# A change to a kernel

A Trainium2 kernel in raw Bass. Each change is traced through the code before it is run; then its result is given, and at the end why.

## The inputs

From the reference program:

~~~python
kernel_name = 'mk_decoder_postln_d1_seqx_r4_2f5ab5'
~~~

The reference program's inputs, by name, type and shape:

~~~text
x: float32 [8, 256, 256]
ctx_1024: float32 [8, 256, 256]
L0_attn_Wq: float32 [256, 256]
L0_attn_Wk: float32 [256, 256]
L0_attn_Wv: float32 [256, 256]
L0_attn_Wf: float32 [256, 256]
L0_attn_g_norm_w: float32 [64]
L0_attn_Wo: float32 [256, 256]
L0_xattn_W_Q: float32 [16, 256, 16]
L0_xattn_W_K: float32 [16, 256, 16]
L0_xattn_W_V: float32 [16, 256, 16]
L0_xattn_g_w: float32 [256, 256]
L0_xattn_g_b: float32 [256]
L0_xattn_out_w: float32 [256, 256]
L0_xattn_out_b: float32 [256]
L0_ffn_w1: float32 [256, 1024]
L0_ffn_b1: float32 [1024]
L0_ffn_w2: float32 [1024, 256]
L0_ffn_b2: float32 [256]
~~~

## The kernel

This version passes the check below. Parts that the changes do not touch are left out, as marked.

~~~python
import numpy as np
import concourse.bass as bass
from concourse import mybir
from concourse.alu_op_type import AluOpType as ALU
F32, F32R = mybir.dt.float32, mybir.dt.float32r
ACT = mybir.ActivationFunctionType
AX = mybir.AxisListType
B, T, D = 8, 256, 256
P = 128
NC = T // P
KK = D // P
HA, MA = 4, 64
HB, EB = 16, 16
F = 1024
NF = F // P
TT = 512
NT = B * T // TT
EPS = 1e-5
BIG = 1e30
PACK = T * KK
def decoder_kernel(nc, x_tok, x_feat, c_feat, wq, wk, wv, wf, gcol, wo, rq, rk, rv, gw, gb, ow, ob,
                   w1, b1, w2, b2, ident, mask, decay_w, rope, parity, state_mask, out):
    place = {}
    def sb(name, shape):
        place[name] = (nc.sbuf_base + 31) // 32 * 32
        return nc.alloc_sbuf_tensor(name, shape, F32)
    def over(name, shape, dtype, at, start=0):
        return nc.alloc_sbuf_tensor_at(name, shape, dtype, offset=place[at] + 4 * start)
    def sem(name):
        return nc.alloc_semaphore(name)
    def halves(ap):
        return ap.rearrange("p (c d) -> p c d", c=NC)
    W2 = sb("W2", [P, NF, D])
    Wq, Wk, Wv, Wf = (W2[:, 2 * n:2 * n + 2, :] for n in range(4))
    def split_weight(name, at, start=0):
        return (nc.alloc_sbuf_tensor(name + "h", [P, KK, D], F32R), over(name + "l", [P, KK, D], F32R, at, start))
    Wo, Gcol = sb("Wo", [P, KK, D]), sb("Gcol", [P, 1])
    RQ, RK, RV, GW, OW = (sb(n, [P, KK, D]) for n in ("RQ", "RK", "RV", "GW", "OW"))
    Wq2, Wk2, Wv2 = (split_weight(w, "W2", n * PACK) for n, w in enumerate(("Wq", "Wk", "Wv")))
    Wo2, RQ2, RK2, RV2, GW2, OW2 = (split_weight(w, w) for w in ("Wo", "RQ", "RK", "RV", "GW", "OW"))
    GB, OB, B2 = sb("GB", [P, D]), sb("OB", [P, D]), sb("B2", [P, D])
# ... lines 42 to 54 left out
    def split_tile(name, at=None):
        lower = over(name + "l", [P, KK, T], F32R, at) if at else nc.alloc_sbuf_tensor(name + "l", [P, KK, T], F32R)
        return nc.alloc_sbuf_tensor(name + "h", [P, KK, T], F32R), lower
    xTp, thq, thk = sb("xTp", [P, KK, T]), sb("thq", [P, PACK]), sb("thk", [P, PACK])
    xTp2 = split_tile("xTp", "xTp")
    kTs, qTs, vs = sb("kTs", [P, PACK]), sb("qTs", [P, PACK]), sb("vs", [P, PACK])
    work_a = sb("work_a", [P, 12 * PACK])
# ... lines 62 to 67 left out
    PT = Sm
    Hv = sb("Hv", [P, D])
    osq = lg
    on, onT = pa, split_tile("onT")
# ... lines 72 to 74 left out
    cT2 = split_tile("cT", "cT")
    x1b, x1T = sb("x1b", [P, NC, D]), split_tile("x1T")
    work_c = sb("work_c", [P, 10 * PACK])
    qc, qs, kc, ks = (work_c[:, n * PACK:(n + 1) * PACK] for n in range(4))
    qx, kx, vb = qc, kc, sb("vb", [P, D])
    Vp = work_b[:, 4 * PACK:].rearrange("p (a w) -> p a w", a=NC * KK)
    gz, gt = sb("gz", [P, PACK]), sb("gt", [P, PACK])
    gate = gt
    qxT = sb("qxT", [P, KK, P])
    qxP = work_c[:, 4 * PACK:6 * PACK].rearrange("p (g c a t) -> p g c a t", g=KK, c=NC, a=2)
    kxT = work_c[:, 6 * PACK:7 * PACK].rearrange("p (g c t) -> p g c t", g=KK, c=NC)
    St = sb("St", [P, KK, P])
    NR = 8
    RS = 3
    Sb = work_c[:, 7 * PACK:10 * PACK].rearrange("p (n x) -> p n x", n=RS)
    rsq = gz
    rvar, rr = sb("rvar", [P, NC * HB]), sb("rr", [P, NC * HB])
    rnm, rgT = sb("rnm", [P, PACK]), split_tile("rgT")
    rg = rnm
    yB, x2 = x1b, sb("x2", [P, NC, D])
    xT = [halves(qc), halves(qs)]
    az = kc, ks
    bnB, mvB, rsB = sb("bnB", [P, NC, 6]), sb("mvB", [P, NC, 2]), sb("rsB", [P, NC])
    W1 = sb("W1", [P, KK, F])
    W1h, W2h = over("W1h", [P, KK, F], F32R, "work_a"), over("W2h", [P, NF, D], F32R, "work_a", 4 * PACK)
    W1l, W2l = over("W1l", [P, KK, F], F32R, "W1"), over("W2l", [P, NF, D], F32R, "W2")
    x2Th, x2Tl = over("x2Th", [P, B, PACK], F32R, "work_b"), over("x2Tl", [P, B, PACK], F32R, "f_all")
    HR = 4
    hid = over("hid", [P, HR, TT], F32, "work_a", 8 * PACK)
    hidh, hidl = (over(name, [P, HR, TT], F32R, "work_c", n * HR * TT) for n, name in enumerate(("hidh", "hidl")))
    x2b = over("x2b", [P, 4, D], F32, "work_c", 8 * PACK)
    yF, xo = (over(name, [P, 4, D], F32, "work_b", (B + 2 * n) * PACK) for n, name in enumerate(("yF", "xo")))
    bnF, mvF, rsF = sb("bnF", [P, 4, 6]), sb("mvF", [P, 4, 2]), sb("rsF", [P, 4])
    bank = [nc.alloc_psum_tensor(f"bank{n}", [P, 512], F32) for n in range(8)]
    s_w_loop0, s_w_qkv, s_w_a, s_w_b, s_w_f = sem("w_loop0"), sem("w_qkv"), sem("w_a"), sem("w_b"), sem("w_f")
    s_xT = [sem("xT_even"), sem("xT_odd")]
    s_xTp = sem("xTp_in")
    s_xres, s_cT, s_out = sem("xres_in"), sem("cT_in"), sem("out_stored")
    s_half, s_wo, s_rvm, s_rv = sem("half"), sem("wo_scaled"), sem("rv_mean"), sem("rv_centred")
    s_pwh, s_pwl = sem("weights_upper"), sem("weights_lower")
    s_xph, s_xpl, s_cTh, s_cTl = sem("xTp_upper"), sem("xTp_lower"), sem("cT_upper"), sem("cT_lower")
    s_onTh, s_x1Th, s_rgTh = sem("onT_upper"), sem("x1T_upper"), sem("rgT_upper")
    s_Vp0 = sem("value_windows_cleared")
    s_qp, s_kp, s_vp, s_zp = sem("q_psum"), sem("k_psum"), sem("v_psum"), sem("z_psum")
    s_thq, s_thk, s_v, s_az, s_e = sem("q_tanh"), sem("k_tanh"), sem("v_kept"), sem("z_abs"), sem("z_exp")
    s_q, s_k, s_mz, s_ln, s_f = sem("q_kept"), sem("k_kept"), sem("z_min"), sem("z_ln"), sem("f_kept")
    s_ex, s_sg = sem("gate_exp"), sem("slot_gain")
    s_Ep, s_E01p, s_eq, s_ek, s_ex01 = sem("E_psum"), sem("E01_psum"), sem("e_query"), sem("e_key"), sem("e_next")
    s_kb, s_kb01 = sem("key_gain"), sem("key_gain_next")
    s_Sp, s_Sm = sem("S_psum"), sem("S_masked")
    s_kbTp, s_kbT = sem("kbT_psum"), sem("kbT")
    s_Lp, s_lg, s_mx, s_lc, s_pe = sem("L_psum"), sem("logits"), sem("logit_max"), sem("logits_shifted"), sem("p_exp")
    s_Z, s_zz, s_pa, s_paTp, s_paT = sem("p_sum"), sem("p_sum_sq"), sem("p_decayed"), sem("paT_psum"), sem("paT")
    s_PTp, s_PT, s_Hvp, s_Hv = sem("PT_psum"), sem("PT_masked"), sem("Hv_psum"), sem("Hv")
    s_Op, s_osq, s_ms, s_rn0, s_rn, s_on = sem("O_psum"), sem("O_sq"), sem("O_ms"), sem("rn_var"), sem("rn"), sem("O_normed")
    s_onTp, s_onT, s_Yp, s_yA = sem("onT_psum"), sem("onT"), sem("Y_psum"), sem("yA")
    s_bnA, s_mvA, s_rsA, s_x1 = sem("bnA"), sem("mvA"), sem("rsA"), sem("x1")
    s_va, s_zz2 = sem("varA_eps"), sem("Z2_eps")
    s_x1b, s_x1Tp, s_x1T = sem("x1_plus_bias"), sem("x1T_psum"), sem("x1T")
    s_bqp, s_bkp, s_bvp, s_bgp = sem("bq_psum"), sem("bk_psum"), sem("bv_psum"), sem("bg_psum")
    s_qcs, s_kcs, s_qx, s_kx, s_vb = sem("q_rope_parts"), sem("k_rope_parts"), sem("q_roped"), sem("k_roped"), sem("bv")
    s_gz, s_gt, s_gate = sem("gate_z"), sem("gate_tanh"), sem("gate")
    s_qxTp, s_kxTp, s_qxT, s_qxP, s_kxT = sem("qxT_psum"), sem("kxT_psum"), sem("qxT"), sem("qxP"), sem("kxT")
    s_Stp, s_St = sem("state_psum"), sem("state")
    s_Sbp, s_Sb, s_ret = sem("ret_scores_psum"), sem("ret_scores"), sem("ret_group_summed")
    s_rsq, s_rvar, s_rr0, s_rr, s_rnm, s_rg = sem("ret_sq"), sem("ret_var"), sem("ret_var_eps"), sem("ret_rstd"), sem("ret_normed"), sem("ret_gated")
    s_rgTp, s_rgT, s_Y2p, s_yB = sem("rgT_psum"), sem("rgT"), sem("Y2_psum"), sem("yB")
    s_bnB, s_mvB, s_rsB, s_x2, s_x2k = sem("bnB"), sem("mvB"), sem("rsB"), sem("x2"), sem("x2_kept")
    s_vb2 = sem("varB_eps")
# ... lines 144 to 150 left out
    def logit_bank(n):
        return bank[(7, 4)[n % 2]]
    def heads(ap, h):
        return ap.rearrange("p (g e) -> p g e", g=NC * h)
    def per_head(stat, h, e):
        return stat.unsqueeze(2).to_broadcast([P, NC * h, e])
    def after(eng, semaphore, count):
        if not isinstance(count, int) or count > 0:
            eng.wait_ge(semaphore, count)
    def rows(count):
        return min(count, B) if isinstance(count, int) else count
    def quarters(ap, n):
        return ap.rearrange("p (h t) -> p h t", h=n)
    mask_two = Mask.ap().rearrange("p a t -> p (a t)").unsqueeze(1).to_broadcast([P, 2, 2 * P])
    causal_two = Mask[:, 0, :].unsqueeze(1).to_broadcast([P, 2, P])
    causal_four = Mask[:, 0, :].unsqueeze(1).to_broadcast([P, 4, P])
    def wide(b, c, hh):
        o = c * D + hh * MA
        return bank[b][:, o:o + P]
    def used(b):
        return bank[b].ap().rearrange("p (q m) -> p q m", q=4)[:, :, 0:MA]
    def packed(ap):
        return ap.rearrange("p (q m) -> p q m", q=4)
    def both_chunks(row_bias):
        return row_bias.unsqueeze(1).to_broadcast([P, NC, D])
    def swapped(ap):
        return ap.rearrange("p (n two) -> p n two", two=2)[:, :, ::-1]
    block = nc.Block()
    with block:
        @block.sync
        def _(sp):
            sp.dma_start(Wf, wf).then_inc(s_w_loop0, 16)
            def load_xT(n):
                if n >= 2:
                    sp.wait_ge(s_zp, n - 1)
                sp.dma_start(xT[n % 2][:], x_feat[n]).then_inc(s_xT[n % 2], 16)
            load_xT(0)
            load_xT(1)
            sp.dma_start(xTp[:], x_feat[0]).then_inc(s_xTp, 16)
            for w, src in ((Wv, wv), (Wq, wq), (Wk, wk)):
                sp.dma_start(w, src).then_inc(s_w_qkv, 16)
            load_xT(2)
            load_xT(3)
            for w, src in ((DecayW, decay_w), (Mask, mask), (Ident, ident), (Wo, wo), (Gcol, gcol)):
                sp.dma_start(w[:], src).then_inc(s_w_a, 16)
            sp.dma_start(xres[:], x_tok[0]).then_inc(s_xres, 16)
            sp.dma_start(cT[:], c_feat[0]).then_inc(s_cT, 16)
            sp.wait_ge(s_kp, 1)
            sp.dma_start(xTp[:], x_feat[1]).then_inc(s_xTp, 16)
            for w, src in ((RV, rv), (OW, ow), (RQ, rq), (RK, rk), (GW, gw), (GB, gb), (OB, ob),
                           (Rope, rope), (Parity, parity), (StateMask, state_mask)):
                sp.dma_start(w[:], src).then_inc(s_w_b, 16)
            for n in range(4, B):
                load_xT(n)
            for w, src in ((W1, w1), (B1, b1), (B2, b2)):
                sp.dma_start(w[:], src).then_inc(s_w_f, 16)
            def load_rows(i):
                sp.wait_ge(s_kp, i)
                sp.dma_start(xTp[:], x_feat[i]).then_inc(s_xTp, 16)
                sp.wait_ge(s_yA, i - 1)
                sp.dma_start(xres[:], x_tok[i - 1]).then_inc(s_xres, 16)
                sp.wait_ge(s_bvp, i - 1)
                sp.dma_start(cT[:], c_feat[i - 1]).then_inc(s_cT, 16)
            with sp.Fori(2, B) as i:
                load_rows(i)
            sp.wait_ge(s_yA, B - 1)
            sp.dma_start(xres[:], x_tok[B - 1]).then_inc(s_xres, 16)
            sp.wait_ge(s_bvp, B - 1)
            sp.dma_start(cT[:], c_feat[B - 1]).then_inc(s_cT, 16)
            sp.wait_ge(s_kp, B)
            sp.dma_start(W2[:], w2).then_inc(s_w_f, 16)
            with sp.Fori(0, NT) as n:
                sp.wait_ge(s_xo, 4 * n + 4)
                sp.dma_start(out[n], xo[:]).then_inc(s_out, 16)
            sp.wait_ge(s_out, 16 * NT)
        @block.tensor
        def _(pe):
            mm, tr = nc.tensor.matmul, nc.tensor.transpose
            def forget(n):
                pe.wait_ge(s_xT[n % 2], 16 * (n // 2 + 1))
                if n >= 2:
                    pe.wait_ge(s_mz, n - 1)
                    pe.wait_ge(s_az, n - 1)
                for c in range(NC):
                    for kk in range(KK):
                        last = mm(logit_bank(n)[:, c * D:(c + 1) * D], xT[n % 2][:, kk, c * P:(c + 1) * P], Wf[:, kk, :],
                                  start=kk == 0, stop=kk == KK - 1)
                last.then_inc(s_zp, 1)
            pe.wait_ge(s_w_loop0, 16)
            forget(0)
            forget(1)
            def three_passes(a, b):
                return [(u, w, kk) for kk in range(KK) for u, w in ((a[0], b[0]), (a[0], b[1]), (a[1], b[0]))]
            def p_v(i):
                pe.wait_ge(s_xpl, i + 1)
                after(pe, s_Sb, NR * (i - 2) + 6)
                project(bank[6], xTp2, Wv2, s_vp)
            def p_qk(i, b, w, done, n):
                after(pe, s_Sb, NR * (i - 2) + n)
                for g in range(KK):
                    for m, (w_part, x_part, kk) in enumerate(three_passes(w, xTp2)):
                        last = mm(bank[b][:, g * T:(g + 1) * T], w_part[:, kk, g * P:(g + 1) * P], x_part[:, kk, :],
                                  start=m == 0, stop=m == 3 * KK - 1)
                last.then_inc(done, 1)
            def a_decay(i):
                pe.wait_ge(s_f, i + 1)
                after(pe, s_on, 2 * i)
                mm(bank[0][:, 0:D], DecayW[:, 0, :], f_all[:, i, 0:D], start=True, stop=True)
                mm(bank[0][:, D:2 * D], DecayW[:, 0, :], f_all[:, i, D:2 * D], start=True, stop=True).then_inc(s_Ep, 1)
                mm(bank[1][:, 0:D], DecayW[:, 1, :], f_all[:, i, 0:D], start=True, stop=False)
                mm(bank[1][:, 0:D], DecayW[:, 2, :], f_all[:, i, D:2 * D], start=False, stop=True).then_inc(s_E01p, 1)
            def a_scores(i):
                pe.wait_ge(s_k, i + 1)
                pe.wait_ge(s_q, i + 1)
                after(pe, s_onT, i)
                after(pe, s_yA, i)
                for g in range(KK):
                    for hh in range(2):
                        r = slice(64 * hh, 64 * hh + 64)
                        last = mm(bank[2 + hh][:, g * T:(g + 1) * T], kTs[r, g * T:g * T + P], qTs[r, g * T:(g + 1) * T],
                                  start=True, stop=True)
                last.then_inc(s_Sp, 1)
                pe.wait_ge(s_ek, i + 1)
                pe.wait_ge(s_ex01, i + 1)
                for g in range(KK):
                    for hh in range(2):
                        r = slice(64 * hh, 64 * hh + 64)
                        last = mm(bank[hh][:, g * P:(g + 1) * P], kTs[r, g * T + P:(g + 1) * T],
                                  qTs[r, g * T + P:(g + 1) * T], start=True, stop=True)
                last.then_inc(s_Sp, 1)
            def transposes(dst, src, ready, count, done, chunk_major=True):
                pe.wait_ge(ready, count)
                for g in range(KK):
                    for c in range(NC):
                        o = (g * NC + c) * P
                        i = c * D + g * P if chunk_major else o
                        last = tr(dst[:, o:o + P], src[:, i:i + P], Ident[:])
                last.then_inc(done, 1)
            def a_kbT(i):
                pe.wait_ge(s_Sm, 4 * i + 4)
                transposes(bank[0], kb, s_kb, i + 1, s_kbTp)
# ... lines 292 to 302 left out
            def a_paT(i):
                after(pe, s_kxT, i)
                transposes(bank[1], pa, s_pa, i + 1, s_paTp, chunk_major=False)
            def a_weights(i):
# ... lines 307 to 313 left out
                last.then_inc(s_PTp, 1)
            def a_state(i):
                pe.wait_ge(s_kbT, i + 1)
                pe.wait_ge(s_v, i + 1)
                for g in range(KK):
                    last = mm(bank[0][:, g * P:(g + 1) * P], kb01[:, g * P:(g + 1) * P], vs[:, g * P:(g + 1) * P],
                              start=True, stop=True)
                last.then_inc(s_Hvp, 1)
# ... lines 322 to 333 left out
            def project(dst, srcT, w, done):
                for c in range(NC):
                    for m, (x_part, w_part, kk) in enumerate(three_passes(srcT, w)):
                        last = mm(dst[:, c * D:(c + 1) * D], x_part[:, kk, c * P:(c + 1) * P], w_part[:, kk, :],
                                  start=m == 0, stop=m == 3 * KK - 1)
                last.then_inc(done, 1)
            def a_onT(i):
                transposes(bank[2], on, s_on, 2 * i + 2, s_onTp, chunk_major=False)
            def a_project(i):
                pe.wait_ge(s_onT, i + 1)
                pe.wait_ge(s_pwl, 4)
                project(bank[3], onT, Wo2, s_Yp)
            def b_k(i):
                pe.wait_ge(s_cTl, i + 1)
                pe.wait_ge(s_v, rows(i + 2))
                project(bank[6], cT2, RK2, s_bkp)
            def b_x1T(i):
                pe.wait_ge(s_k, rows(i + 2))
                transposes(bank[5], x1.ap().rearrange("p c d -> p (c d)"), s_x1, NC * (i + 1), s_x1Tp)
            def b_qg(i):
                pe.wait_ge(s_x1T, i + 1)
                project(bank[5], x1T, RQ2, s_bqp)
                pe.wait_ge(s_kcs, i + 1)
                project(bank[6], x1T, GW2, s_bgp)
            def b_v(i):
                after(pe, s_rnm, i)
                project(bank[7], cT2, RV2, s_bvp)
            def b_kxT(i):
                transposes(bank[1], kx, s_kx, i + 1, s_kxTp)
            def b_qxT(i):
                transposes(bank[5], qx, s_qx, i + 1, s_qxTp)
            def b_state(i):
                pe.wait_ge(s_vb, i + 1)
                for g in range(KK):
                    last = mm(bank[7][:, g * P:(g + 1) * P], kx[:, g * P:(g + 1) * P], vb[:, g * P:(g + 1) * P],
                              start=True, stop=True)
                last.then_inc(s_Stp, 1)
# ... lines 371 to 383 left out
            def b_sum(i, n):
                c, j = n // 4, n % 4
                pe.wait_ge(s_Sb, NR * i + n + 1)
                if n == 0:
                    pe.wait_ge(s_St, i + 1)
                    for g in range(KK):
                        mm(bank[7][:, D + g * P:D + (g + 1) * P], qxT[:, g, :], St[:, g, :], start=g == 0, stop=False,
                           skip_group_check=True)
                for g in range(KK):
                    for par in range(2):
                        h = 2 * j + par
                        last = mm(bank[7][:, c * D + g * P:c * D + (g + 1) * P],
                                  Sb[:, n % RS, (2 * g + par) * P:(2 * g + par + 1) * P],
                                  Vp[:, c * KK + g, h * P:(h + 1) * P], start=False, stop=True, skip_group_check=True)
                last.then_inc(s_ret, 1)
            def b_rgT(i, b=4):
                pe.wait_ge(s_q, rows(i + 3))
                transposes(bank[b], rg, s_rg, i + 1, s_rgTp)
            def b_project(i, b=4):
                pe.wait_ge(s_rgT, i + 1)
                project(bank[b], rgT, OW2, s_Y2p)
            def b_x2T(i, b=0):
                pe.wait_ge(s_Hv, rows(i + 3))
                transposes(bank[b], x2.ap().rearrange("p c d -> p (c d)"), s_x2, NC * (i + 1), s_x2Tp)
            def step(p, a, b, c, gates=False):
                if a is not None:
                    a_decay(a)
                    a_scores(a)
                if gates:
                    forget(2)
                if b is not None:
                    b_x1T(b)
                    b_k(b)
                if a is not None:
                    a_kbT(a)
                if gates:
                    forget(3)
                if a is not None:
                    a_logits(a)
                if gates:
                    forget(4)
                    forget(5)
                if b is not None:
                    b_kxT(b)
                if c is not None:
                    b_rgT(c)
                if b is not None:
                    b_qg(b)
                    b_v(b)
                if c is not None:
                    b_project(c)
                if b is not None:
                    b_qxT(b)
                if a is not None:
                    a_state(a)
                if b is not None:
                    b_state(b)
                if a is not None:
                    a_paT(a)
                if b is not None:
                    for n in range(RS):
                        b_scores(b, n)
                    b_sum(b, 0)
                    b_scores(b, 3)
                if c is not None:
                    b_x2T(c)
                if a is not None:
                    a_weights(a)
                if gates:
                    forget(6)
                if b is not None:
                    b_sum(b, 1)
                    b_scores(b, 4)
                    b_sum(b, 2)
                if a is not None:
                    a_out(a)
                if b is not None:
                    b_scores(b, 5)
                    b_sum(b, 3)
                    b_scores(b, 6)
                    b_sum(b, 4)
                    b_scores(b, 7)
                    b_sum(b, 5)
                if gates:
                    forget(7)
                    pe.wait_ge(s_mz, B)
                    pe.wait_ge(s_az, B)
                if p is not None:
                    p_v(p)
                if a is not None:
                    a_onT(a)
                if b is not None:
                    b_sum(b, 6)
                if p is not None:
                    p_qk(p, 4, Wq2, s_qp, 7)
                if a is not None:
                    a_project(a)
                if b is not None:
                    b_sum(b, 7)
                if p is not None:
                    p_qk(p, 5, Wk2, s_kp, 8)
            pe.wait_ge(s_az, 2)
            pe.wait_ge(s_mz, 2)
            pe.wait_ge(s_pwl, 3)
            step(0, None, None, None)
            pe.wait_ge(s_w_a, 5 * 16)
            step(1, 0, None, None, gates=True)
            pe.wait_ge(s_pwl, 9)
            step(2, 1, 0, None)
            with pe.Fori(3, B) as i:
                step(i, i - 1, i - 2, i - 3)
            step(None, B - 1, B - 2, B - 3)
            step(None, None, B - 1, B - 2)
            xh, xl = (x.rearrange("p (n r) x -> p n r x", r=2) for x in (x2Th, x2Tl))
            def ffn_up(n, f):
                passes = [(w, x, kk) for kk in range(KK) for w, x in ((W1h, xh), (W1h, xl), (W1l, xh))]
                for m, (w, x, kk) in enumerate(passes):
                    last = mm(bank[f % HR].ap().rearrange("p (r t) -> p r t", r=2), w[:, kk, f * P:(f + 1) * P],
                              x[:, n, :, kk * T:(kk + 1) * T],
                              start=m == 0, stop=m == len(passes) - 1)
                last.then_inc(s_hp, 1)
            def ffn_down(n, f):
                pe.wait_ge(s_hl, NF * n + f + 1)
                if f == 0:
                    after(pe, s_yF, 4 * n)
                for t in range(4):
                    for m, (h, w) in enumerate(((hidh, W2h), (hidh, W2l), (hidl, W2h))):
                        last = mm(bank[4 + t // 2][:, (t % 2) * D:(t % 2 + 1) * D], h[:, f % HR, t * P:(t + 1) * P], w[:, f, :],
                                  start=f == 0 and t % 2 == 0 and m == 0, stop=f == NF - 1 and m == 2, skip_group_check=True)
                last.then_inc(s_hused, 1)
            def ffn(n, last_row=None):
                pe.wait_ge(s_xl, 2 * n + 2)
                for f in range(3):
                    ffn_up(n, f)
                for f in range(NF):
                    if f + 3 < NF:
                        if f + 3 >= 4:
                            pe.wait_ge(s_h, NF * n + f)
                        ffn_up(n, f + 3)
                    ffn_down(n, f)
                    if last_row is not None and f == 2:
                        b_rgT(last_row, 6)
                    if last_row is not None and f == 4:
                        b_project(last_row, 6)
                    if last_row is not None and f == 7:
                        b_x2T(last_row, 7)
            pe.wait_ge(s_wl, 2)
            pe.wait_ge(s_x2T, B - 1)
            ffn(0, last_row=B - 1)
            with pe.Fori(1, NT) as n:
                ffn(n)
        @block.scalar
        def _(act):
            activation = nc.scalar.activation
            def split_upper(dst, src, done):
                activation(dst, src, ACT.Copy).then_inc(done, 1)
            def forget(n):
                act.wait_ge(s_zp, n + 1)
                if n >= 2:
                    act.wait_ge(s_e, n - 1)
                activation(az[n % 2], logit_bank(n)[:], ACT.Abs).then_inc(s_az, 1)
                act.wait_ge(s_az, n + 1)
                activation(e_all[:, n, :], az[n % 2], ACT.Exp, scale=-1.0).then_inc(s_e, 1)
            def forget_ln(n0, n1):
                act.wait_ge(s_e, n1)
                activation(e_all[:, n0:n1, :], e_all[:, n0:n1, :], ACT.Ln, bias=1.0).then_inc(s_ln, n1 - n0)
            forget(0)
            forget(1)
            forget_ln(0, 2)
            act.wait_ge(s_w_qkv, 3 * 16)
            for w2, w in ((Wv2, Wv), (Wq2, Wq), (Wk2, Wk)):
                split_upper(w2[0][:], w, s_pwh)
            act.wait_ge(s_xTp, 16)
            split_upper(xTp2[0][:], xTp[:], s_xph)
            def split_c(i):
                act.wait_ge(s_cT, 16 * (i + 1))
                split_upper(cT2[0][:], cT[:], s_cTh)
            def p_split(i):
                if isinstance(i, int) and i == 0:
                    return
                act.wait_ge(s_xTp, 16 * (i + 1))
                split_upper(xTp2[0][:], xTp[:], s_xph)
            def p_v(i):
                act.wait_ge(s_vp, i + 1)
                after(act, s_Op, i)
                activation(vs[:], bank[6][:], ACT.Copy).then_inc(s_v, 1)
            def p_tanh(i, b, ready, th, done, used_by):
                act.wait_ge(ready, i + 1)
                after(act, used_by, i)
                activation(th[:], bank[b][:], ACT.Tanh, scale=0.5).then_inc(done, 1)
            def a_gains(i):
                act.wait_ge(s_f, i + 1)
                after(act, s_kb, i)
                after(act, s_kb01, i)
                activation(ex[:], f_all[:, i, :], ACT.Exp, scale=0.125).then_inc(s_ex, 1)
                act.wait_ge(s_Ep, i + 1)
                after(act, s_pa, i)
                activation(eq.rearrange("p (g c x) -> p c g x", g=KK, c=NC),
                           bank[0].ap().rearrange("p (c g x) -> p c g x", g=KK, c=NC), ACT.Exp).then_inc(s_eq, 1)
                activation(ek[:], bank[0][:], ACT.Exp, scale=-1.0).then_inc(s_ek, 1)
                act.wait_ge(s_E01p, i + 1)
                activation(ex01[:], bank[1][:, 0:D], ACT.Exp).then_inc(s_ex01, 1)
            def a_kbT(i):
                act.wait_ge(s_kbTp, i + 1)
                after(act, s_PTp, i)
                activation(kbT.rearrange("p g c t -> p (g c t)"), bank[0][:], ACT.Copy).then_inc(s_kbT, 1)
            def a_exp(i):
                act.wait_ge(s_lc, i + 1)
                after(act, s_onTp, i)
                activation(pe_x[:], lg[:], ACT.Exp, scale=1.0 / 32.0).then_inc(s_pe, 1)
            def a_state(i):
                act.wait_ge(s_Hvp, i + 1)
                after(act, s_Op, i)
                for hh in range(2):
                    r = slice(64 * hh, 64 * hh + 64)
                    last = activation(Hv[r, :].rearrange("p (g m) -> p g m", g=KK)[:, :, 64 * hh:64 * hh + 64],
                                      bank[0][r, 0:D].rearrange("p (g m) -> p g m", g=KK)[:, :, 64 * hh:64 * hh + 64], ACT.Copy)
                last.then_inc(s_Hv, 1)
            def a_paT(i):
                act.wait_ge(s_paTp, i + 1)
                activation(paT.rearrange("p g c t -> p (g c t)"), bank[1][:], ACT.Copy).then_inc(s_paT, 1)
            def a_square(i):
                act.wait_ge(s_Op, i + 1)
                after(act, s_ms, i)
                for g in range(KK):
                    activation(packed(osq[:, g * D:(g + 1) * D]), used(g), ACT.Square).then_inc(s_osq, 1)
            def a_onT(i):
                act.wait_ge(s_onTp, i + 1)
                after(act, s_Yp, i)
                split_upper(onT[0].ap().rearrange("p k t -> p (k t)"), bank[2][:], s_onTh)
            def b_x1T(i):
                act.wait_ge(s_x1Tp, i + 1)
                after(act, s_bgp, i)
                split_upper(x1T[0].ap().rearrange("p k t -> p (k t)"), bank[5][:], s_x1Th)
            def b_v(i):
                act.wait_ge(s_bvp, i + 1)
                after(act, s_ret, NR * i)
                activation(vb[:], bank[7][:, 0:D], ACT.Copy)
                activation(Vp.rearrange("p a (h w) -> p a h w", w=P + EB)[:, :, :, 0:EB],
                           bank[7].ap().rearrange("p (a h e) -> p a h e", a=NC * KK, e=EB), ACT.Copy).then_inc(s_vb, 1)
            def b_gate(i):
                act.wait_ge(s_gz, i + 1)
                after(act, s_rg, i)
                activation(gt[:], gz[:], ACT.Tanh, scale=0.5).then_inc(s_gt, 1)
            def b_kxT(i):
                act.wait_ge(s_kxTp, i + 1)
                activation(kxT.rearrange("p g c t -> p (g c t)"), bank[1][:], ACT.Copy).then_inc(s_kxT, 1)
            def b_qxT(i):
                act.wait_ge(s_qxTp, i + 1)
                qp = bank[5].ap().rearrange("p (g c t) -> p (g c) t", g=KK, c=NC)
                for par in range(2):
                    activation(qxP[:, :, :, par, :].rearrange("p g c t -> p (g c) t"), qp, ACT.Copy,
                               scale=Parity[:, par:par + 1])
                activation(qxT[:], bank[5].ap().rearrange("p (g c t) -> p g c t", g=KK, c=NC)[:, :, 1, :],
                           ACT.Copy).then_inc(s_qxP, 1)
            def b_square(i):
                act.wait_ge(s_ret, NR * (i + 1))
                act.wait_ge(s_gate, i + 1)
                activation(rsq[:], bank[7][:], ACT.Square).then_inc(s_rsq, 1)
            def b_rgT(i, b=4):
                act.wait_ge(s_rgTp, i + 1)
                after(act, s_Y2p, i)
                split_upper(rgT[0].ap().rearrange("p k t -> p (k t)"), bank[b][:], s_rgTh)
            def b_x2T(i, b=0):
                act.wait_ge(s_x2Tp, i + 1)
                activation(x2T_all[:, i, :], bank[b][:], ACT.Copy).then_inc(s_x2T, 1)
            def split_weights():
                act.wait_ge(s_wo, 1)
                act.wait_ge(s_w_b, 10 * 16)
                act.wait_ge(s_rv, 1)
                for w2, w in ((Wo2, Wo), (RK2, RK), (RQ2, RQ), (GW2, GW), (RV2, RV), (OW2, OW)):
                    split_upper(w2[0][:], w[:], s_pwh)
            def split_ffn_weights():
                act.wait_ge(s_w_f, 4 * 16)
                act.wait_ge(s_Yp, B)
                split_upper(W1h[:], W1[:], s_wh)
                split_upper(W2h[:], W2[:], s_wh)
            def step(p, a, b, c, setup=False, ffn_weights=False):
                if a is not None:
                    a_gains(a)
                if setup:
                    forget(2)
                if b is not None:
                    b_x1T(b)
                if a is not None:
                    a_kbT(a)
                if setup:
                    forget(3)
                if b is not None:
                    b_kxT(b)
                if c is not None:
                    b_rgT(c)
                if a is not None:
                    a_exp(a)
                if setup:
                    forget(4)
                    forget(5)
                if b is not None:
                    b_v(b)
                    b_gate(b)
                    b_qxT(b)
                if a is not None:
                    a_state(a)
                    a_paT(a)
                if setup:
                    forget(6)
                    split_weights()
                if ffn_weights:
                    split_ffn_weights()
                if c is not None:
                    b_x2T(c)
                if p is not None:
                    p_split(p)
                if a is not None:
                    split_c(a)
                    a_square(a)
                if setup:
                    forget(7)
                    forget_ln(2, B)
                if p is not None:
                    p_v(p)
                if a is not None:
                    a_onT(a)
                if p is not None:
                    p_tanh(p, 4, s_qp, thq, s_thq, s_q)
                if b is not None:
                    b_square(b)
                if p is not None:
                    p_tanh(p, 5, s_kp, thk, s_thk, s_k)
# ... lines 713 to 721 left out
            def split_x2(n):
                for r in range(2):
                    act.wait_ge(s_x2T, 2 * n + r + 1)
                    split_upper(x2Th[:, 2 * n + r, :], x2T_all[:, 2 * n + r, :], s_xh)
            def ffn(n, last_row=None):
                for f in range(NF):
                    if last_row is not None and f == 6:
                        b_rgT(last_row, 6)
                    if f == 5 and not (isinstance(n, int) and n == NT - 1):
                        split_x2(n + 1)
                    act.wait_ge(s_hp, NF * n + f + 1)
                    after(act, s_hl, NF * n + f + 1 - HR)
                    activation(hid[:, f % HR, :], bank[f % HR][:], ACT.Gelu, bias=B1[:, f:f + 1]).then_inc(s_h, 1)
                    act.wait_ge(s_h, NF * n + f + 1)
                    after(act, s_hused, NF * n + f + 1 - HR)
                    activation(hidh[:, f % HR, :], hid[:, f % HR, :], ACT.Copy).then_inc(s_hh, 1)
                if last_row is not None:
                    b_x2T(last_row, 7)
            act.wait_ge(s_ret, NR * B)
            act.wait_ge(s_qcs, B)
            split_x2(0)
            ffn(0, last_row=B - 1)
            with act.Fori(1, NT - 1) as n:
                ffn(n)
            ffn(NT - 1)
        @block.vector
        def _(dve):
            v = nc.vector
            def split_lower(dst, src, upper, ready, count, done):
                dve.wait_ge(ready, count)
                v.tensor_tensor(dst, src, upper.bitcast(F32), ALU.subtract).then_inc(done, 1)
            def split_bank(parts, b, ready, i, done):
                split_lower(parts[1].ap().rearrange("p k t -> p (k t)"), bank[b][:],
                            parts[0].ap().rearrange("p k t -> p (k t)"), ready, i + 1, done)
            def forget(n):
                dve.wait_ge(s_az, n + 1)
                v.tensor_scalar(f_all[:, n, :], logit_bank(n)[:], 0.0, None, ALU.min).then_inc(s_mz, 1)
            def p_swish(i, b, th, ready, dst, done):
                dve.wait_ge(ready, i + 1)
                after(dve, s_Sp, 2 * i)
                v.scalar_tensor_tensor(dst[:], th[:], 1.0, bank[b][:], ALU.add, ALU.mult).then_inc(done, 1)
            for tile, value in ((Hv, 0.0), (Half, -0.5), (One, 1.0), (Eps, EPS), (EpsA, MA * EPS), (EpsB, EB * EPS)):
                dve.memset(tile[:], value).then_inc(s_half, 1)
            forget(0)
            forget(1)
            dve.wait_ge(s_mz, 2)
            dve.wait_ge(s_ln, 2)
            v.tensor_tensor(f_all[:, 0:2, :], f_all[:, 0:2, :], e_all[:, 0:2, :], ALU.subtract).then_inc(s_f, 2)
            for n, (w2, w) in enumerate(((Wv2, Wv), (Wq2, Wq), (Wk2, Wk))):
                split_lower(w2[1][:], w, w2[0][:], s_pwh, n + 1, s_pwl)
            def layer_norm_stats(i, y, bn, mv, s_y, s_bn, s_mv, tiles, counts=1):
                dve.wait_ge(s_y, counts * (i + 1))
                for c in range(tiles):
                    v.bn_stats(bn[:, c, :], y[:, c, :]).then_inc(s_bn, 1)
                for c in range(tiles):
                    dve.wait_ge(s_bn, tiles * i + c + 1)
                    dve.nop(nofuse=True)
                    v.bn_aggr(mv[:, c, :], bn[:, c, :]).then_inc(s_mv, 1)
            def layer_norm_apply(i, y, mv, rs, s_rs, tiles, dst, s_dst):
                dve.wait_ge(s_rs, i + 1)
                for c in range(tiles):
                    v.tensor_scalar(dst[:, c, :], y[:, c, :], mv[:, c, 0:1], rs[:, c:c + 1], ALU.subtract, ALU.mult)\
                        .then_inc(s_dst, 1)
            def a_keys(i):
                dve.wait_ge(s_ex, i + 1)
                v.tensor_scalar(ex[:], ex[:], -1.0, 1.0, ALU.mult, ALU.add).then_inc(s_sg, 1)
                dve.wait_ge(s_ek, i + 1)
                dve.wait_ge(s_sg, i + 1)
                after(dve, s_Lp, i)
                v.scalar_tensor_tensor(kb[:], ek[:], BIG, ex[:], ALU.min, ALU.mult).then_inc(s_kb, 1)
                dve.wait_ge(s_ex01, i + 1)
                after(dve, s_Hvp, i)
                v.tensor_tensor(kb01[:], ex01[:], ex[:, 0:D], ALU.mult).then_inc(s_kb01, 1)
            def a_mask(i):
                after(dve, s_Op, i)
                for n, b in enumerate((2, 3)):
                    dve.wait_ge(s_Sp, 2 * i + 1)
                    v.tensor_tensor(quarters(Sm[:, n, :], 2), quarters(bank[b][:], 2), mask_two, ALU.mult).then_inc(s_Sm, 1)
                for hh in range(2):
                    dve.wait_ge(s_Sp, 2 * i + 2)
                    v.tensor_tensor(quarters(Sm[:, 2, hh * T:(hh + 1) * T], 2), quarters(bank[hh][:, 0:T], 2), causal_two,
                                    ALU.mult).then_inc(s_Sm, 1)
            def a_softmax(i):
                dve.wait_ge(s_Lp, i + 1)
# ... lines 806 to 813 left out
            def a_sum(i):
                dve.wait_ge(s_pe, i + 1)
                after(dve, s_zz, i)
                v.tensor_reduce(Zs[:], heads(pe_x[:], HA), AX.X, ALU.add).then_inc(s_Z, 1)
                dve.wait_ge(s_Z, i + 1)
                v.scalar_tensor_tensor(pa[:], eq[:], BIG, pe_x[:], ALU.min, ALU.mult).then_inc(s_pa, 1)
            def a_weights(i):
                for hh in range(2):
                    dve.wait_ge(s_PTp, i + 1)
                    v.tensor_tensor(quarters(PT[:, hh, :], 4), quarters(bank[2 + hh][:], 4), causal_four, ALU.mult).then_inc(s_PT, 1)
            def a_norm(i):
                dve.wait_ge(s_osq, 2 * i + 2)
                after(dve, s_rn0, i)
                v.tensor_reduce(ms[:], heads(osq[:], HA), AX.X, ALU.add).then_inc(s_ms, 1)
            def a_normed(i):
                dve.wait_ge(s_rn, i + 1)
                dve.wait_ge(s_paTp, i + 1)
                for g in range(KK):
                    v.tensor_tensor(packed(on[:, g * D:(g + 1) * D]), used(g),
                                    rn[:, 4 * g:4 * g + 4].unsqueeze(2).to_broadcast([P, 4, MA]), ALU.mult).then_inc(s_on, 1)
# ... lines 834 to 839 left out
            def a_x1(i):
                after(dve, s_x1b, i)
                layer_norm_apply(i, yA, mvA, rsA, s_rsA, NC, x1, s_x1)
            def b_rope(i, src, s_ready, c_out, s_out, kind, s_done, *s_used):
                dve.wait_ge(s_ready, i + 1)
                for s in s_used:
                    after(dve, s, i)
                v.tensor_tensor(c_out, bank[src][:], Rope[:, 2 * kind].rearrange("p c d -> p (c d)"), ALU.mult)
                v.tensor_tensor(s_out.rearrange("p (n two) -> p n two", two=2), swapped(bank[src][:]),
                                Rope[:, 2 * kind + 1].rearrange("p c (n two) -> p (c n) two", two=2), ALU.mult)\
                    .then_inc(s_done, 1)
            def b_gate(i):
                dve.wait_ge(s_bgp, i + 1)
                v.tensor_tensor(halves(gz[:]), halves(bank[6][:]), both_chunks(GB[:]), ALU.add).then_inc(s_gz, 1)
            def b_gate2(i):
                dve.wait_ge(s_gt, i + 1)
                v.scalar_tensor_tensor(gate[:], gt[:], 1.0, gz[:], ALU.add, ALU.mult).then_inc(s_gate, 1)
            def b_state(i):
                dve.wait_ge(s_Stp, i + 1)
                v.tensor_tensor(St.ap().rearrange("p g d -> p (g d)"), bank[7][:, 0:D],
                                StateMask.ap().rearrange("p g d -> p (g d)"), ALU.mult).then_inc(s_St, 1)
            def b_mask(i, n):
                dve.wait_ge(s_Sbp, NR * i + n + 1)
                if n >= RS:
                    dve.wait_ge(s_ret, NR * i + n - RS + 1)
                v.tensor_tensor(quarters(Sb[:, n % RS, :], 4), quarters(bank[4 + n % RS][:], 4), causal_four, ALU.mult).then_inc(s_Sb, 1)
            def b_norm(i):
                dve.wait_ge(s_rsq, i + 1)
                after(dve, s_rr0, i)
                v.tensor_reduce(rvar[:], heads(rsq[:], HB), AX.X, ALU.add).then_inc(s_rvar, 1)
# ... lines 870 to 881 left out
            def b_x2(i):
                after(dve, s_x2k, i)
                after(dve, s_x2Tp, i)
                layer_norm_apply(i, yB, mvB, rsB, s_rsB, NC, x2, s_x2)
            def scale_weights():
                dve.wait_ge(s_w_a, 5 * 16)
                v.tensor_scalar(Wo[:], Wo[:], Gcol[:, 0:1], MA ** 0.5, ALU.mult, ALU.mult).then_inc(s_wo, 1)
                dve.wait_ge(s_w_b, 10 * 16)
                v.tensor_scalar(OW[:], OW[:], 0.5 * EB ** 0.5, None, ALU.mult)
                rv_heads = RV.ap().rearrange("p k (h e) -> p (k h) e", e=EB)
# ... lines 892 to 897 left out
            def split_weights():
                for n, (w2, w) in enumerate(((Wo2, Wo), (RK2, RK), (RQ2, RQ), (GW2, GW), (RV2, RV), (OW2, OW))):
                    split_lower(w2[1][:], w[:], w2[0][:], s_pwh, n + 4, s_pwl)
            def step(p, a, b, c, setup=False):
                if a is not None:
# ... lines 903 to 974 left out
            def split_x2(n):
                for r in range(2):
                    split_lower(x2Tl[:, 2 * n + r, :], x2T_all[:, 2 * n + r, :], x2Th[:, 2 * n + r, :],
                                s_xh, 2 * n + r + 1, s_xl)
            def ffn(n, last_row=None):
                first, last = (isinstance(n, int) and n == m for m in (0, NT - 1))
                for f in range(NF):
                    if f == 2 and not first:
                        layer_norm_stats(n - 1, yF, bnF, mvF, s_yF, s_bnF, s_mvF, 4, counts=4)
                    if f == 4 and not first:
                        layer_norm_apply(n - 1, yF, mvF, rsF, s_rsF, 4, xo, s_xo)
                    if f == 2 and last_row is not None:
                        b_gated(last_row)
                    if f == 6 and last_row is not None:
                        split_bank(rgT, 6, s_rgTh, last_row, s_rgT)
                    if f == 6 and not last:
                        split_x2(n + 1)
                    after(dve, s_hused, NF * n + f + 1 - HR)
                    split_lower(hidl[:, f % HR, :], hid[:, f % HR, :], hidh[:, f % HR, :], s_hh, NF * n + f + 1, s_hl)
                if last_row is not None:
                    b_residual(last_row, 6)
# ... lines 996 to 1011 left out
        def _(pool):
            g = nc.gpsimd
            def rstd(dst, var, eps, n, s_mid, s_done, i):
                g.tensor_tensor(dst, var, eps[:].to_broadcast([P, n]), ALU.add).then_inc(s_mid, 1)
                pool.wait_ge(s_mid, i + 1)
                g.tensor_tensor(dst, dst, Half[:, 0:n], ALU.pow).then_inc(s_done, 1)
            def split_lower(dst, src, upper, ready, count, done):
                pool.wait_ge(ready, count)
                g.tensor_tensor(dst[:], src[:], upper[:].bitcast(F32), ALU.subtract).then_inc(done, 1)
            def a_decayed(i):
                pool.wait_ge(s_Z, i + 1)
                g.tensor_tensor(zz[:], Zs[:], Zs[:], ALU.mult).then_inc(s_zz, 1)
# ... lines 1024 to 1032 left out
            def a_rstd(i):
                pool.wait_ge(s_mvA, NC * (i + 1))
                after(pool, s_x1, NC * i)
                rstd(rsA[:], mvA[:, :, 1], Eps, NC, s_va, s_rsA, i)
            def b_bias(i):
                pool.wait_ge(s_x1, NC * (i + 1))
                after(pool, s_x2, NC * i)
                g.tensor_tensor(x1b[:], x1[:], both_chunks(OB[:]), ALU.add).then_inc(s_x1b, 1)
            def b_rope_k(i):
                pool.wait_ge(s_kcs, i + 1)
                g.tensor_tensor(kx[:], kc[:], ks[:], ALU.add).then_inc(s_kx, 1)
            def b_rope_q(i):
                pool.wait_ge(s_qcs, i + 1)
                g.tensor_tensor(qx[:], qc[:], qs[:], ALU.add).then_inc(s_qx, 1)
            def b_norm(i):
                pool.wait_ge(s_rvar, i + 1)
                after(pool, s_rnm, i)
                rstd(rr[:], rvar[:], EpsB, NC * HB, s_rr0, s_rr, i)
# ... lines 1051 to 1056 left out
            def step(p, a, b, c, ffn_weights=False):
                if b is not None:
                    b_rope_k(b)
                    b_rope_q(b)
                if c is not None:
                    b_rstd(c)
                if b is not None:
                    b_bias(b)
                if p is not None:
                    split_lower(xTp2[1], xTp, xTp2[0], s_xph, p + 1, s_xpl)
                if a is not None:
                    split_lower(cT2[1], cT, cT2[0], s_cTh, a + 1, s_cTl)
                    a_decayed(a)
                    a_norm(a)
                    a_rstd(a)
                if ffn_weights:
                    split_lower(W1l, W1, W1h, s_wh, 1, s_wl)
                    split_lower(W2l, W2, W2h, s_wh, 2, s_wl)
                if b is not None:
                    b_norm(b)
# ... lines 1077 to 1079 left out
            step(1, 0, None, None)
            pool.wait_ge(s_mz, B)
            pool.wait_ge(s_ln, B)
            g.tensor_tensor(f_all[:, 2:B, :], f_all[:, 2:B, :], e_all[:, 2:B, :], ALU.subtract).then_inc(s_f, B - 2)
            pool.wait_ge(s_w_b, 10 * 16)
            step(2, 1, 0, None)
            with pool.Fori(3, B) as i:
# ... lines 1087 to 1089 left out
            def ffn(n):
                pool.wait_ge(s_x2k, 2 * n + 2)
                after(pool, s_yF, 4 * n)
                for r in range(2):
                    last = g.tensor_tensor(x2b[:, 2 * r:2 * r + 2, :], halves(x2_all[:, 2 * n + r, :]), both_chunks(B2[:]), ALU.add)
                last.then_inc(s_x2b, 1)
            def ffn_rstd(n):
                pool.wait_ge(s_mvF, 4 * (n + 1))
                rstd(rsF[:], mvF[:, :, 1], Eps, 4, s_vf, s_rsF, n)
# ... lines 1099 to 1105 left out
def shape_constants():
# ... lines 1107 to 1109 left out
    mid = P // 2 - 1
    src, tok = s[:, None], s[None, :]
    own = ((src > mid) & (src <= tok)).astype(np.float32) - ((src <= mid) & (src > tok)).astype(np.float32)
    later = (src > tok).astype(np.float32)
    nxt = (src <= mid).astype(np.float32) * np.ones((P, P), np.float32)
    decay_w = np.stack([own, later, nxt], axis=1) / np.float32(8.0)
    f32 = np.float32
# ... lines 1117 to 1139 left out
def kernel(x, ctx_1024, L0_attn_Wq, L0_attn_Wk, L0_attn_Wv, L0_attn_Wf, L0_attn_g_norm_w, L0_attn_Wo,
# ... lines 1141 to 1144 left out
    def tokens(a):
        return a.reshape(B, NC, P, D).transpose(0, 2, 1, 3)
    def features(a):
        return a.transpose(0, 2, 1).reshape(B, KK, P, T).transpose(0, 2, 1, 3)
    def weight(w):
        return w.reshape(w.shape[0] // P, P, w.shape[1]).transpose(1, 0, 2)
    def head_weight(w):
        return weight(w.transpose(1, 0, 2).reshape(D, D))
    def row(b):
        return np.broadcast_to(b[None, :], (P, D))
    arrays = dict(
        x_tok=tokens(x), x_feat=features(x), c_feat=features(ctx_1024),
        wq=weight(L0_attn_Wq), wk=weight(L0_attn_Wk), wv=weight(L0_attn_Wv), wf=weight(L0_attn_Wf),
        gcol=np.concatenate([L0_attn_g_norm_w] * 2)[:, None], wo=weight(L0_attn_Wo),
        rq=head_weight(L0_xattn_W_Q), rk=head_weight(L0_xattn_W_K), rv=head_weight(L0_xattn_W_V),
        gw=weight(L0_xattn_g_w.transpose(1, 0)), gb=row(L0_xattn_g_b),
        ow=weight(L0_xattn_out_w.transpose(1, 0)), ob=row(L0_xattn_out_b),
        w1=weight(L0_ffn_w1), b1=L0_ffn_b1.reshape(NF, P).transpose(1, 0), w2=weight(L0_ffn_w2), b2=row(L0_ffn_b2),
        **shape_constants())
    nc = bacc.Bacc("TRN2", target_bir_lowering=False, num_devices=1)
    ins, feed = {}, {}
    for name, a in arrays.items():
        a = np.ascontiguousarray(a)
        feed[f"in_{name}"] = a
        ins[name] = nc.dram_tensor(f"in_{name}", a.shape, mybir.dt.from_np(a.dtype), kind="ExternalInput").ap()
    out = nc.dram_tensor("out_rows", (NT, P, 4, D), F32, kind="ExternalOutput").ap()
# ... lines 1171 to 1175 left out
~~~

## The check

Each version is built for the chip and then run in the instruction-level simulator with its race detector on. The run must end, and the outputs must be finite and agree with the reference within bounds. A version can fail by a data race, a semaphore race, a deadlock, NaN or inf, wrong values, a read of memory that it has not written, or a refusal by the build. The simulator fills memory that was never written with NaN and refuses most reads of bytes that still belong to an earlier tile.

## Change 1, to the kernel above

~~~diff
--- before.py
+++ after.py
@@ -246,6 +246,10 @@
                 after(pe, s_Sb, NR * (i - 2) + 6)
                 project(bank[6], xTp2, Wv2, s_vp)
             def p_qk(i, b, w, done, n):
+                if isinstance(i, int) and i == 0:
+                    pe.wait_ge(s_az, 2)
+                    pe.wait_ge(s_mz, 2)
+                    pe.wait_ge(s_pwl, 3)
                 after(pe, s_Sb, NR * (i - 2) + n)
                 for g in range(KK):
                     for m, (w_part, x_part, kk) in enumerate(three_passes(w, xTp2)):
@@ -430,12 +434,12 @@
                 if b is not None:
                     b_qg(b)
                     b_v(b)
+                if a is not None:
+                    a_state(a)
+                if b is not None:
+                    b_qxT(b)
                 if c is not None:
                     b_project(c)
-                if b is not None:
-                    b_qxT(b)
-                if a is not None:
-                    a_state(a)
                 if b is not None:
                     b_state(b)
                 if a is not None:
@@ -482,9 +486,7 @@
                     b_sum(b, 7)
                 if p is not None:
                     p_qk(p, 5, Wk2, s_kp, 8)
-            pe.wait_ge(s_az, 2)
-            pe.wait_ge(s_mz, 2)
-            pe.wait_ge(s_pwl, 3)
+            pe.wait_ge(s_pwl, 1)
             step(0, None, None, None)
             pe.wait_ge(s_w_a, 5 * 16)
             step(1, 0, None, None, gates=True)
@@ -548,13 +550,15 @@
                 act.wait_ge(s_e, n1)
                 activation(e_all[:, n0:n1, :], e_all[:, n0:n1, :], ACT.Ln, bias=1.0).then_inc(s_ln, n1 - n0)
             forget(0)
+            act.wait_ge(s_xTp, 16)
+            split_upper(xTp2[0][:], xTp[:], s_xph)
+            act.wait_ge(s_w_qkv, 16)
+            split_upper(Wv2[0][:], Wv, s_pwh)
             forget(1)
             forget_ln(0, 2)
             act.wait_ge(s_w_qkv, 3 * 16)
-            for w2, w in ((Wv2, Wv), (Wq2, Wq), (Wk2, Wk)):
+            for w2, w in ((Wq2, Wq), (Wk2, Wk)):
                 split_upper(w2[0][:], w, s_pwh)
-            act.wait_ge(s_xTp, 16)
-            split_upper(xTp2[0][:], xTp[:], s_xph)
             def split_c(i):
                 act.wait_ge(s_cT, 16 * (i + 1))
                 split_upper(cT2[0][:], cT[:], s_cTh)
@@ -763,12 +767,13 @@
             for tile, value in ((Hv, 0.0), (Half, -0.5), (One, 1.0), (Eps, EPS), (EpsA, MA * EPS), (EpsB, EB * EPS)):
                 dve.memset(tile[:], value).then_inc(s_half, 1)
             forget(0)
+            split_lower(Wv2[1][:], Wv, Wv2[0][:], s_pwh, 1, s_pwl)
             forget(1)
             dve.wait_ge(s_mz, 2)
             dve.wait_ge(s_ln, 2)
             v.tensor_tensor(f_all[:, 0:2, :], f_all[:, 0:2, :], e_all[:, 0:2, :], ALU.subtract).then_inc(s_f, 2)
-            for n, (w2, w) in enumerate(((Wv2, Wv), (Wq2, Wq), (Wk2, Wk))):
-                split_lower(w2[1][:], w, w2[0][:], s_pwh, n + 1, s_pwl)
+            for n, (w2, w) in enumerate(((Wq2, Wq), (Wk2, Wk))):
+                split_lower(w2[1][:], w, w2[0][:], s_pwh, n + 2, s_pwl)
             def layer_norm_stats(i, y, bn, mv, s_y, s_bn, s_mv, tiles, counts=1):
                 dve.wait_ge(s_y, counts * (i + 1))
                 for c in range(tiles):
~~~

### Trace

**Step 1. The hunks in order.**
- `p_qk`: for a Python `i == 0`, PE waits on `s_az` 2, `s_mz` 2 and `s_pwl` 3 before writing bank 4 or 5.
- PE `step`: `a_state` (bank 0, `s_Hvp`) moves ahead of `b_qxT` (bank 5) and `b_project` (bank 4); those two also swap.
- PE before `step(0, ...)`: the three waits become `pe.wait_ge(s_pwl, 1)`.
- ACT setup: the `xTp` split (`s_xph`) and the `Wv` split (`s_pwh`) move between `forget(0)` and `forget(1)`; the `Wv` split follows a new `act.wait_ge(s_w_qkv, 16)`. The Wq and Wk splits keep the wait for 48.
- DVE setup: the lower split of `Wv` moves between the two forgets; the remaining pair waits at `n + 2`.

**Step 2. PE start, `p_v(0)` with fewer waits.** Does bank 6 or any operand now lack an order? `forget(0)` and `forget(1)` write `logit_bank`, banks 7 and 4. `p_v(0)` writes bank 6, so `s_az` and `s_mz` do not guard it. Its operands are `xTp2` and `Wv2`. `pe.wait_ge(s_xpl, i + 1)` waits for Pool's lower part of `xTp`, which follows `s_xph` 1 and so the upper part. `s_pwl` 1 comes from DVE's first `split_lower`, of `Wv`, which itself waits on `s_pwh` 1, the ACT upper part of `Wv`. Both parts are written before the matmul, provided the source itself was in SBUF.

**Step 3. `p_qk(0)`.** Bank 4 was `logit_bank(1)`, read by ACT Abs and DVE min. The new waits, `s_az` 2 and `s_mz` 2, cover both reads, and `s_pwl` 3 covers the Wq and Wk splits. `step(0, None, None, None)` passes the literal 0, so the guard is taken. In the `Fori` loop `i` is not an int and the guard is skipped; later steps do not need it. This place closes on `isinstance(i, int) and i == 0`.

**Step 4. Split counts.** ACT increments `s_pwh` in the order Wv 1, Wq 2, Wk 3. DVE waits 1 for Wv, then `n + 2` gives 2 and 3 for Wq and Wk. `s_pwl` follows as 1, 2, 3. The later six weights wait from `n + 4`, that is 4 to 9, and PE's `s_pwl` 9 keeps its meaning. The lower parts sit on their own sources: `split_weight(w, "W2", n * PACK)` puts Wv at 2 * 512 floats, which is `W2[:, 4:6, :]`, exactly `Wv`. The in-place subtraction runs after ACT's read through `s_pwh`.

**Step 5. Can the setup order deadlock?** ACT `forget(0)` needs `s_zp` 1, from PE after `s_w_loop0` and `xT[0]`. `s_xTp` 16 and `s_w_qkv` come from SP DMAs issued before `load_xT(2)`, so they wait on nothing computed. DVE's split needs `s_pwh` 1, which ACT gives before `forget(1)`. ACT `forget(1)` needs `s_zp` 2, which PE gives without waiting on DVE. No cycle appears here.

**Step 6. `act.wait_ge(s_w_qkv, 16)`: which increments can meet it?** SP issues
`for w, src in ((Wv, wv), (Wq, wq), (Wk, wk)): sp.dma_start(w, src).then_inc(s_w_qkv, 16)`
with no wait between the three. All three can be in flight together and all raise one semaphore, to a total of 48. The old ACT code waited for 48, the full total, which no subset can meet. The new wait asks for 16.

The Trainium skill's page on DMA bandwidth and descriptors says that a DMA's 16 is made of one increment per participating SDMA engine, that completion is not FIFO per issuing engine, and that with two DMAs in flight on one semaphore an earlier threshold can pass through the later DMA's early completions. Each transfer here is 128 partitions, so 16 engines each post 1. For instance, eleven engines done with Wv and five of those also done with Wq give 11 + 5 = 16 while five engines' share of Wv has not landed. A completed Wq alone can also give 16.

Does another wait before `split_upper(Wv2[0][:], Wv, s_pwh)` order the Wv load? `s_zp` 1 depends on `s_w_loop0` and `s_xT[0]`; `s_xTp` 16 belongs to the `xTp` DMA, issued earlier than Wv. None says that Wv landed. The full 48 is waited for only after the split. So the wait is one that different increments can meet, and the split can read bytes of `Wv` that are not yet written.

**Step 7. Contrast with the other DMA semaphores.** `s_xT` is divided into even and odd, and `load_xT(2)` waits for `s_zp` 1, which follows PE's wait on the first even load. The second `xTp` load waits for `s_kp` 1, after the split that waited for 16. `s_w_a`, `s_w_b` and `s_w_f` are waited for at 80, 160 and 64, the full sums of their printed loads. Only `s_w_qkv` now has a partial threshold with several DMAs in flight, so the finding of step 6 stands alone.

**Step 8. The moved `a_state`.** It waits for `s_kbT` and `s_v`, and reads `kb01` and `vs`. Did the blocks it passed carry an order for `kb01`? At `step(1, 0, None, None, gates=True)` both `b` and `c` are None, so for a = 0 they never stood in front of it. `a_logits` and `a_kbT` still precede it, and `a_kbT` still waits for `s_Sm` 4i+4. Bank 0 is drained by ACT before `s_kbT`. The later write by `b_x2T` still waits for `s_Hv`.

**Step 9. `b_qxT` before `b_project`.** Banks 5 and 4 differ. `b_qxT(b)` waits for `s_qx`, from Pool's `b_rope_q`, itself after DVE's `s_qcs`, which needs `s_bqp` from `b_qg`. A cycle would need DVE to wait for `s_Y2p` of row c before the query rope of row b. Pool places `b_rope_q(b)` ahead of `b_rstd(c)`, which does not prove DVE's order. The DVE `step` body is left out, so nothing is concluded against the swap.

**Step 10. Weighing.** The PE reordering and the counts show no printed fault. The setup has one certain defect by construction: a threshold of 16 on a semaphore that three unordered DMAs raise to 48. It is met near the start, on ACT, before any of the reordered steps with `b` or `c` run. The same missing order also leaves the Wv read racing with its load, but the direct form is a wait that other DMAs' increments can satisfy. The forecast is a semaphore race at `s_w_qkv`, with a data race on `Wv` as the next most likely report.

Verdict before the run: it fails with a semaphore race (chance of passing: 6 in 100).

### Result

The version failed with a semaphore race.

~~~text
SemaphoreRace: Activation (I-1837) waits for semaphore $101 w_qkv >= 16, which can be met by SP (I-79) (incremented it to 16) and also by SP (I-81) (incremented it to 48): on hardware the wait may pass after either.
~~~

## Trying a fix

Step 6 found this fault. The message's wait is Activation I-1837 on $101 `w_qkv` >= 16; SP I-79 and I-81 are loads on that one semaphore, the latter reaching 48. One repair is a count that only the `Wv` load raises, so `Wv` gets its own semaphore.

~~~diff
--- before.py
+++ after.py
@@ -110,4 +110,5 @@
     s_xT = [sem("xT_even"), sem("xT_odd")]
     s_xTp = sem("xTp_in")
+    s_w_v = sem("w_v")
     s_xres, s_cT, s_out = sem("xres_in"), sem("cT_in"), sem("out_stored")
     s_half, s_wo, s_rvm, s_rv = sem("half"), sem("wo_scaled"), sem("rv_mean"), sem("rv_centred")
@@ -188,5 +189,6 @@
             load_xT(1)
             sp.dma_start(xTp[:], x_feat[0]).then_inc(s_xTp, 16)
-            for w, src in ((Wv, wv), (Wq, wq), (Wk, wk)):
+            sp.dma_start(Wv, wv).then_inc(s_w_v, 16)
+            for w, src in ((Wq, wq), (Wk, wk)):
                 sp.dma_start(w, src).then_inc(s_w_qkv, 16)
             load_xT(2)
@@ -553,9 +555,9 @@
             act.wait_ge(s_xTp, 16)
             split_upper(xTp2[0][:], xTp[:], s_xph)
-            act.wait_ge(s_w_qkv, 16)
+            act.wait_ge(s_w_v, 16)
             split_upper(Wv2[0][:], Wv, s_pwh)
             forget(1)
             forget_ln(0, 2)
-            act.wait_ge(s_w_qkv, 3 * 16)
+            act.wait_ge(s_w_qkv, 2 * 16)
             for w2, w in ((Wq2, Wq), (Wk2, Wk)):
                 split_upper(w2[0][:], w, s_pwh)
~~~

Only one DMA raises `s_w_v`, so 16 means all of `Wv` has landed, and 32 is the full total of the remaining pair on `s_w_qkv`. The early split stays and SP gains no wait. The risks are one more semaphore, a left-out wait for 48, and a fault in the moved `b_qxT` or `a_state` that the early stop hid, since the Vector `step` is not printed. These weigh less than the closed race. Chance of passing: 84 in 100.

The patched version passed the check.

The run confirms that `Wv` on its own `s_w_v`, with 32 as the full total left on `s_w_qkv`, passes the check; the patched version was not run on a chip. The patch cures the fault without a new wait on SP and keeps the early split. What it gives up is one more semaphore. The moved `a_state`, `b_qxT` and `b_project` passed only together with the rest, so none is proven alone.

## Why change 1 failed

The deciding rule is in the Trainium skill's page on DMA: two DMAs in flight on one semaphore can fill a partial threshold with the later one's engine increments. The kernel before the change waited only for `3 * 16`, which needs every increment of all three loads. By that page a chip would be harmed: ACT could split a `Wv` that has not fully landed. The harm itself was not run.

The trace in hindsight. Step 6 decided it, and its sum of 11 + 5 = 16 holds. Its next sentence, that a completed Wq alone can give 16, does not hold for a chip: both loads are issued by SP and run on the same 16 engines, and on each engine the increment for Wq lands only after that engine's earlier writes, those of Wv among them. The early count comes from a mixture of the two loads, as in the sum.

Step 7 holds as well. For `s_xT` its printed ordering names only `load_xT(2)`, but the wait on `s_zp` at `n - 1` in `load_xT` covers each later load of the same parity.

The patched version passed with the reordering of `a_state`, `b_qxT` and `b_project` untouched. Step 9 had left that swap open because the DVE `step` is left out. The data race on `Wv` that step 10 named as next most likely was not reported.

To carry over. When a change lowers a wait on a semaphore that several DMAs raise, check which of them can be in flight when the wait is met. The wait is safe when it counts every increment of all of those; DMAs that are ordered after the wait need not be counted.
